# A change to a kernel

A Trainium2 kernel in raw Bass. Each change is traced through the code before it is run; then its result is given, and at the end why.

## The inputs

The reference program's inputs, by name, type and shape:

~~~text
L0_attn_x: float32 [16, 256, 128]
L0_attn_w_qkv: float32 [384, 128]
L0_attn_b_qkv: float32 [384]
L0_attn_w_o: float32 [128, 128]
L0_attn_b_o: float32 [128]
L0_ffn_Wqkv: float32 [384, 128]
L0_ffn_bqkv: float32 [384]
L0_ffn_Wo: float32 [128, 128]
L0_ffn_bo: float32 [128]
L0_ffn_g1: float32 [128]
L0_ffn_be1: float32 [128]
L0_ffn_g2: float32 [128]
L0_ffn_be2: float32 [128]
L0_ffn_Wg: float32 [8, 128]
L0_ffn_W1: float32 [8, 128, 512]
L0_ffn_b1: float32 [8, 512]
L0_ffn_W2: float32 [8, 512, 128]
L0_ffn_b2: float32 [8, 128]
~~~

## The kernel

This version passes the check below. Parts that the changes do not touch are left out, as marked.

~~~python
from contextlib import ExitStack
import concourse.bass as bass
from concourse import mybir
F32 = mybir.dt.float32
BF16 = mybir.dt.bfloat16
I32 = mybir.dt.int32
ALU = mybir.AluOpType
ACT = mybir.ActivationFunctionType
AX = mybir.AxisListType
P = 128
B1, L1 = 16, 256
H1, C1 = 16, 8
SCALE1 = 1.0 / float(P) ** 0.5
EPS = 1e-5
NT = B1 * L1 // P
HALF = 8
# ... lines 17 to 20 left out
def count(value):
    return max(value, 0) if isinstance(value, int) else value
def first_layer(nc, x, w_qkv, b_qkv, w_o, b_o, ident, identh, minus_half, xs, out, kept, loads2, loaded2, w, loads,
                loaded):
    with ExitStack() as ctx:
        def sb(name, shape, dt=F32):
            return ctx.enter_context(nc.sbuf_tensor(name, shape, dt))
        def pb(name, shape, dt=F32):
            return ctx.enter_context(nc.psum_tensor(name, shape, dt))
        def sem(name):
            return ctx.enter_context(nc.semaphore(name))
# ... lines 32 to 35 left out
        one = sb("one", [1, 1])
# ... lines 37 to 61 left out
        on = sb("on", [P, 8, 4, C1])
# ... lines 63 to 75 left out
        S = {n: sem(n) for n in names}
# ... lines 77 to 96 left out
        def keys(b, h, rows, cols):
            tile, at, i = place(h)
# ... lines 99 to 104 left out
        def queries(b, h, rows, cols):
            tile, at, _ = place(h)
            return q[at:at + rows, b % SLOTS, tile, cols]
        def query_part(b, h, rows, c):
            tile, at, _ = place(h)
# ... lines 110 to 112 left out
        def _(pe):
            T = nc.tensor
# ... lines 115 to 154 left out
            def scores_for_max(b, n):
                h = n ^ 2
                if n == 0:
                    pe.wait_ge(S["q_ok"], 4 * b + 4)
                    pe.wait_ge(S["k_ok"], 2 * b + 2)
# ... lines 160 to 241 left out
        def _(dve):
# ... lines 243 to 254 left out
            def residual(b):
# ... lines 256 to 258 left out
                V.tensor_tensor(out=r1[:, b % 2, :, :], in0=misc[:, 0:2 * P].rearrange("p (c d) -> p c d", c=2),
                                in1=xnb_all[:, 2 * b:2 * b + 2, :], op=ALU.add).then_inc(S["free"], 1)
# ... lines 261 to 264 left out
            def maxima(b, n):
                h = n ^ 2
                dve.wait_ge(S["a_full"], 16 * b + n + 1)
                if n % HALF == 0 and b >= 2:
                    dve.wait_ge(S["turned"], 2 * (b - 2) + n // HALF + 1)
                hf, at = h // HALF, h % HALF
                V.tensor_reduce(nmax[:, b % 2, hf, :, at],
                                psA[:, (16 * b + n) % 3, :].rearrange("p (c m) -> p c m", c=2),
                                AX.X, ALU.max, negate=True).then_inc(S["a_free"], 1)
# ... lines 274 to 334 left out
            dve.sem_inc(S["free"])
# ... lines 336 to 339 left out
            V.tensor_reduce(same32[:, :], ident[:, :].rearrange("p (g r) -> p r g", r=32), AX.X,
                            ALU.add).then_inc(S["m_step"], 1)
            dve.wait_ge(S["m_step"], 1)
            V.tensor_reduce(rows_of[:, :], same32[:, 0:24].rearrange("p (i c) -> p i c", c=C1), AX.X,
                            ALU.add).then_inc(S["m_step"], 1)
            dve.wait_ge(S["m_step"], 2)
            V.tensor_tensor(rows_of[:, :], rows_of[:, :], same32[:, 24:27], ALU.add).then_inc(S["m_step"], 1)
# ... lines 347 to 359 left out
        def _(act):
            A = nc.scalar
            def ready(*name):
                act.wait_ge(S["full"], turns[name] + 1)
            def turned_x(b):
# ... lines 365 to 367 left out
                A.activation(xnT[:, b % 2, :], misc[:, 0:L1], ACT.Copy).then_inc(S["free"], 1)
            def queries_in(b):
                ready("q", b)
                act.wait_ge(S["b_full"], count(16 * (b - SLOTS + 1)))
                for t in range(2):
                    last = A.activation(q[:, b % SLOTS, t, :], misc[:, t * L1:(t + 1) * L1], ACT.Identity,
                                        bias=b_cols[:, t:t + 1])
                    last.then_inc(S["q_ok"], 1)
                act.wait_ge(S["q_ok"], 4 * b + 2)
                act.sem_inc(S["free"])
            def queries_in_parts(b):
                act.wait_ge(S["q_ok"], 4 * b + 2)
                act.wait_ge(S["a_full"], count(16 * (b - 1)))
                for t in range(2):
                    A.activation(qp[:, b % 2, t, :].rearrange("p (c k r) -> p k c r", c=2, r=32),
                                 q[:, b % SLOTS, t, :].rearrange("p (k c r) -> p k c r", c=2, r=32),
                                 ACT.Copy).then_inc(S["q_ok"], 1)
            def keys_in(b):
# ... lines 386 to 388 left out
                for t in range(2):
                    A.activation(kraw[:, b % SLOTS, t, :], misc[:, t * L1:(t + 1) * L1], ACT.Identity,
                                 bias=b_cols[:, 2 + t:3 + t]).then_inc(S["k_ok"], 1)
                act.wait_ge(S["k_ok"], 2 * b + 2)
                act.sem_inc(S["free"])
            def values_in(b):
# ... lines 395 to 400 left out
                act.sem_inc(S["v_ok"])
            def heads(b):
# ... lines 403 to 405 left out
                A.activation(onT[:, :], onR[:, :], ACT.Identity, bias=b_cols[:, 4:5]).then_inc(S["onT_ok"], 1)
            def exponentials(b, h):
                act.wait_ge(S["b_full"], 16 * b + h + 1)
                if h % 4 == 0:
                    act.wait_ge(S["av_done"], count(4 * b + h // 4 - 1))
                A.activation(pr[:, h % PRING, :, :].rearrange("p c l -> p (c l)"), bank_of(b, h), ACT.Exp,
                             scale=SCALE1).then_inc(S["b_free"], 1)
# ... lines 413 to 453 left out
        def _(pool):
# ... lines 455 to 469 left out
            def ln_scale(kind, b, mv):
                step = f"ln{kind}_step"
                pool.wait_ge(S[f"aggr{kind}"], b + 1)
                G.tensor_scalar(ve[kind][:, :], mv[:, :, 1], EPS, None, ALU.add).then_inc(S[step], 1)
# ... lines 474 to 477 left out
            def norm_x(b):
                pool.wait_ge(S["xn_ok"], b)
                ln_scale(0, b, mv_x[:, 2 * b:2 * b + 2, :])
                if b >= 2:
                    pool.wait_ge(S["full"], turns[("xT", b - 2)] + 1)
                for c in range(2):
                    last = G.tensor_scalar(xn[:, b % 2, c, :], x_all[:, 2 * b + c, :], nm[0][:, c:c + 1],
                                           rs[0][:, c:c + 1], ALU.add, ALU.mult)
                last.then_inc(S["xn_ok"], 1)
            def add_bo(b):
                pool.wait_ge(S["xn_ok"], b + 1)
                G.tensor_tensor(xnb_all[:, 2 * b:2 * b + 2, :], xn[:, b % 2, :, :],
                                bo_row[:, :].unsqueeze(1).broadcast_to([P, 2, P]), ALU.add).then_inc(S["xnb_ok"], 1)
            def spread(b):
                pool.wait_ge(S["k_ok"], 2 * b + 2)
                pool.wait_ge(S["b_full"], count(16 * (b - SLOTS + 1)))
                G.tensor_tensor(km[:, b % SLOTS, :, :],
                                kraw[:, b % SLOTS, 0, :].unsqueeze(1).broadcast_to([P, 3, L1]),
                                rows_of[:, :].unsqueeze(2).broadcast_to([P, 3, L1]), ALU.mult).then_inc(S["km_ok"], 1)
            def add_attention(b):
# ... lines 498 to 503 left out
                G.tensor_tensor(x_all[:, 2 * b:2 * b + 2, :], nr[:, :, :], x_all[:, 2 * b:2 * b + 2, :],
                                ALU.add).then_inc(S["x1_ok"], 1)
# ... lines 506 to 522 left out
            def bias_sum(f):
                pool.wait_ge(S["part_ok"], f)
                pool.wait_ge(S["bias_ok"], f)
                G.tensor_tensor(w["bias"][:, :], w["bias"][:, :], w["part"][:, :], ALU.add).then_inc(S["bias_ok"], 1)
            def bias_rest():
                pool.wait_ge(S["bias_ok"], NF)
                G.tensor_tensor(w["bias"][0:1, :], w["bias"][0:1, :], w["b2r"][:, :], ALU.add)
# ... lines 530 to 535 left out
            pool.wait_ge(S["m_step"], 3)
# ... lines 537 to 553 left out
        def _(sp):
            def load_x(k):
                lo, hi = pieces[k]
                sp.dma_start(x_all[:, 2 * lo:2 * hi, :].rearrange("p (b c) d -> p b c d", c=2),
                             x_t[:, lo:hi, :, :]).then_inc(S[f"ld_x{k}"], 16)
            def max_rows(b, hf):
                sp.wait_ge(S["turned"], 2 * b + hf + 1)
                for at in range(HALF):
                    tile, row = ((0, 24), (0, 25), (0, 26), (1, 24))[2 * hf + at // 4]
                    row += 32 * (at % 4)
                    sp.dma_start(q[row:row + 1, b % SLOTS, tile, :], mT[at:P:16, hf, :]).then_inc(S[f"mrow{hf}"], 16)
# ... lines 565 to 603 left out
H2, C2 = 4, 32
S2 = B1
SCALE2 = 1.0 / float(C2) ** 0.5
NSTEP = NT // 2
NE, DF = 8, 512
# ... lines 609 to 611 left out
YROW = P + 16
NPAD = NE + NS - NT
CHUNK = 8
# ... lines 615 to 618 left out
def attention_parameters(nc, ctx, w):
    Wqkv, bqkv, Wo, bo, g1, be1, Wg = w
    u_nat = ctx.enter_context(nc.sbuf_tensor("u_nat", [P, 4, P], F32))
    wg_nat = ctx.enter_context(nc.sbuf_tensor("wg_nat", [NE, P], F32))
    u_col = ctx.enter_context(nc.sbuf_tensor("u_col", [P, 3], F32))
    rows = ctx.enter_context(nc.sbuf_tensor("rows", [P, 3, P], F32))
    loads = [(u_nat[:, 0:3, :], Wqkv.rearrange("(k p) d -> p k d", p=P)), (u_nat[:, 3, :], Wo), (wg_nat[:, :], Wg)]
    loads += [(u_col[:, k:k + 1], bqkv[k * P:(k + 1) * P].rearrange("(p o) -> p o", o=1)) for k in range(3)]
    loads += [(rows[:, k, :], row.partition_broadcast(P)) for k, row in enumerate((bo, g1, be1))]
    return (u_nat, wg_nat, u_col, rows), loads
def second_attention(nc, parameters, loaded2, loads2, ident, identh, minus_half, xs, y_all, logits, w, loaded, loads,
                     y_sorted, slots, slot_i, base, sorting, sent, zeros, pad_i, padded):
    u_nat, wg_nat, u_col, rows = parameters
    with ExitStack() as ctx:
        def sb(name, shape, dt=F32):
            return ctx.enter_context(nc.sbuf_tensor(name, shape, dt))
        def pb(name):
            return ctx.enter_context(nc.psum_tensor(name, [P, 512], F32))
        uT = sb("uT", [P, 4, P])
        wgT = sb("wgT", [P, NE])
        before = sb("before", [P, P])
# ... lines 640 to 644 left out
        mine = sb("mine", [P, CHUNK, NE])
# ... lines 646 to 651 left out
        more = sb("more", [P, NE, NT])
        ends = [sb(f"ends{k}", [P, NE // 2 + NE]) for k in range(2)]
        hop = sb("hop", [P, NE])
        hops = sb("hops", [P, NS, NE])
        row = sb("row", [P, NS])
        past = sb("past", [P, NS, NE])
# ... lines 658 to 664 stand in the diff
        ve_x, ve_y = sb("ve_x", [P, 2]), sb("ve_y", [P, 2])
# ... lines 666 to 672 stand in the diff
        nbias = sb("nbias", [P, 2, H2])
        den = sb("den", [P, 2, 2, H2])
        rden2 = sb("rden2", [P, 2, H2])
        prob = sb("prob", [P, 2, 2, H2, P])
        probT = sb("probT", [P, 2, 512])
        attT = sb("attT", [P, L1])
# ... lines 679 to 685 stand in the diff
        psS = [pb("psS0"), pb("psS1")]
# ... lines 687 to 696 stand in the diff
        def pipeline(iteration):
            def run():
                for t in range(NSTEP + 8):
                    iteration(t, t % 4)
            return run
        def late(t):
# ... lines 703 to 705 left out
        def _(pe):
            T = nc.tensor
            pe.wait_ge(loaded2, 16 * len(loads2))
            for k in range(4):
                last = T.transpose(psS[0][:, k * P:(k + 1) * P], u_nat[:, k, :], ident[:, :])
            last = T.transpose(psS[1][:, 0:NE], wg_nat[:, :], ident[0:NE, 0:NE])
            last.then_inc(S["wT_full"], 1)
            pe.wait_ge(S["wT_ok"], 2)
            def sums(k):
# ... lines 715 to 718 left out
                flat = mine[:, 0:CHUNKS[k][1], :].rearrange("p j e -> p (j e)")
                T.matmul(psAL[:, SUMS:SUMS + n], before[:, :], flat, start=True, stop=True)
                T.matmul(psAL[:, SUMS + n:SUMS + 2 * n], every[:, :], flat, start=True,
                         stop=True).then_inc(S["sums_full"], 1)
            def iteration(t, m):
                if has(t, 1):
                    pe.wait_ge(S["xy_read"], count(t))
                    pe.wait_ge(S["q_ok"], count(t - 1))
                    pe.wait_ge(S["k_ok"], count(t - 1))
                    for k in range(2):
                        last = T.matmul(psQK[:, k * L1:(k + 1) * L1], uT[:, k, :], xy[:, (m - 1) % 2, 0:L1],
                                        start=True, stop=True)
                    last.then_inc(S["qk_full"], 1)
                if has(t, 1) or has(t, 5):
                    pe.wait_ge(S["v2_ok"], count(min(t - 1, NSTEP) if isinstance(t, int) else t - 1))
                    pe.wait_ge(S["r2_ok"], count(t - 5))
                    if has(t, 1):
                        for c in range(2):
                            last = T.matmul(psVO[:, c * P:(c + 1) * P], xy[:, (m - 1) % 2, c * P:(c + 1) * P],
                                            uT[:, 2, :], start=True, stop=True)
                    if has(t, 5):
                        pe.wait_ge(S["att_ok"], count(t - 4))
                        for c in range(2):
                            last = T.matmul(psVO[:, (2 + c) * P:(3 + c) * P], attT[:, c * P:(c + 1) * P],
                                            uT[:, 3, :], start=True, stop=True)
                    last.then_inc(S["vo_full"], 1)
                if has(t, 2):
                    i, n = t - 2, (m - 2) % 2
# ... lines 747 to 760 stand in the diff
                        pe.wait_ge(S["xn2_ok"], count(t + 1))
                        for c in range(2):
                            last = T.transpose(psXY[:, c * P:(c + 1) * P], x2n[:, m % 2, c, :], ident[:, :])
# ... lines 764 to 770 stand in the diff
                    pe.wait_ge(S["att_ok"], count(min(t - 4, NSTEP) if isinstance(t, int) else t - 4))
                    pe.wait_ge(S["lg_ok"], count(t - 8))
                    pe.wait_ge(S["sums_read"], sum(at < t for at in SORT_AT))
                    if t in SORT_AT:
                        sums(SORT_AT[t])
                    if has(t, 4):
                        pe.wait_ge(S["pt_ok"], count(2 * (t - 4) + 2))
                        pe.wait_ge(S["v2_ok"], count(t - 3))
                        for c in range(2):
                            for h in range(H2):
                                last = T.matmul(psAL[C2 * h:C2 * h + C2, c * P:(c + 1) * P],
                                                v2[:, m % 4, c, C2 * h:C2 * h + C2],
                                                probT[:, c, h * P:(h + 1) * P], start=True, stop=True,
                                                tile_position=(0, C2 * h))
                    if has(t, 8):
                        pe.wait_ge(S["xy_read"], count(t))
                        for c in range(2):
                            last = T.matmul(psAL[:, L1 + NE * c:L1 + NE * (c + 1)],
# ... lines 789 to 791 left out
                if has(t, 3):
                    i = t - 3
                    for c in range(2):
                        pe.wait_ge(S["pn_ok"], count(2 * i + c + 1))
                        pe.wait_ge(S["pt_ok"], count(2 * (i - 1) + c + 1))
                        for h in range(H2):
                            last = T.transpose(psP[c][:, h * P:(h + 1) * P], prob[:, (m - 3) % 2, c, h, :],
                                               ident[:, :])
                        last.then_inc(S["pt_full"], 1)
# ... lines 801 to 803 left out
        @block.vector
        def _(dve):
            V = nc.vector
            dve.wait_ge(loaded2, 16 * len(loads2))
            def make_mask():
                V.tensor_reduce(same[:, :], ident[:, :].rearrange("p (s r) -> p r s", r=8), AX.X,
# ... lines 810 to 816 stand in the diff
                for c in range(2):
                    V.bn_stats(st_x[:, c, :], xs_flat[:, bass.ds(i * L1 + c * P, P)]).then_inc(S["xst"], 1)
                for c in range(2):
                    dve.wait_ge(S["xst"], count(2 * i + c + 1))
                    dve.sem_inc(S["passed"])
                    last = V.bn_aggr(mv_x[:, c, :], st_x[:, c, :])
                last.then_inc(S["xagg"], 1)
            def apply_x(i, n):
                dve.wait_ge(S["xrs_ok"], count(i + 1))
                dve.wait_ge(S["xnb2_ok"], count(i - 1))
                dve.wait_ge(S["xy_full"], count(i - 1))
                for c in range(2):
# ... lines 829 to 841 stand in the diff
            def sort_step(instruction):
                sorts[0] += 1
                instruction.then_inc(S["sorting"], 1)
                dve.wait_ge(S["sorting"], sorts[0])
            def mark(k):
                first, n = CHUNKS[k]
# ... lines 848 to 850 left out
                sort_step(V.tensor_reduce(best[:, 0:n], mine_of, AX.X, ALU.max))
                sort_step(V.tensor_tensor(hit[:, 0:n, :], mine_of, best[:, 0:n].unsqueeze(2).broadcast_to([P, n, NE]),
                                          ALU.is_ge))
                sort_step(V.tensor_tensor(ranked[:, 0:n, :], hit[:, 0:n, :],
                                          pref[:, :].unsqueeze(1).broadcast_to([P, n, NE]), ALU.mult))
                sort_step(V.tensor_reduce(best[:, 0:n], ranked[:, 0:n, :], AX.X, ALU.max))
                V.tensor_tensor(mine[:, 0:n, :], ranked[:, 0:n, :],
                                best[:, 0:n].unsqueeze(2).broadcast_to([P, n, NE]), ALU.is_equal
                                ).then_inc(S["mine_ok"], 1)
            def find(k):
# ... lines 861 to 865 left out
                for step in range(steps):
                    a, b = run[step % 2], run[1 - step % 2]
                    sort_step(V.tensor_tensor(b[:, Z:Z + n, :], a[:, Z:Z + n, :],
                                              a[:, Z - 2 ** step:Z + n - 2 ** step, :], ALU.add))
                upto = run[steps % 2]
                V.tensor_tensor(place[:, 0:n, :], psAL[:, SUMS:SUMS + n * NE].rearrange("p (j e) -> p j e", e=NE),
                                upto[:, Z - 1:Z - 1 + n, :], ALU.add).then_inc(S["sums_read"], 1)
                dve.wait_ge(S["sums_read"], k + 1)
                sort_step(V.tensor_tensor(place[:, 0:n, :], place[:, 0:n, :],
                                          base[:, :].unsqueeze(1).broadcast_to([P, n, NE]), ALU.add))
                V.tensor_tensor(base[:, :], base[:, :], upto[:, Z + n - 1, :], ALU.add).then_inc(S["base_ok"], 1)
                sort_step(V.tensor_tensor(place[:, 0:n, :], place[:, 0:n, :], mine[:, 0:n, :], ALU.mult))
                dve.wait_ge(S["base_ok"], k + 1)
                sort_step(V.tensor_reduce(slots[:, first:first + n], place[:, 0:n, :], AX.X, ALU.add))
                V.tensor_copy(slot_i[:, first:first + n], slots[:, first:first + n]).then_inc(S["slots_ok"], 1)
            def finish_y(i, n, t):
                dve.wait_ge(S["yln_step"], 3 * i + 2)
# ... lines 883 to 910 stand in the diff
                        V.tensor_tensor(out=prob[:, n, c, :, :], in0=prob[:, n, c, :, :],
                                        in1=rden2[:, c, :].unsqueeze(2).broadcast_to([P, H2, P]),
                                        op=ALU.mult).then_inc(S["pn_ok"], 1)
                if has(t, 2):
# ... lines 915 to 925 stand in the diff
                    i, n = t - 5, (m - 5) % 2
                    dve.wait_ge(S["vo_full"], count(t))
                    if has(t, 1):
                        dve.wait_ge(S["v2_ok"], count(t))
                    dve.wait_ge(S["y_ok"], count(i - 1))
                    dve.wait_ge(S["xnb2_ok"], count(i + 1))
                    V.tensor_tensor(out=r2[:, n, :, :], in0=psVO[:, L1:2 * L1].rearrange("p (c d) -> p c d", c=2),
                                    in1=y_all[:, bass.ds(i * 2, 2), 0:P], op=ALU.add).then_inc(S["r2_ok"], 1)
# ... lines 934 to 936 left out
                    for c in range(2):
                        dve.wait_ge(S["yst"], count(2 * i + c + 1))
                        dve.sem_inc(S["passed"])
                        last = V.bn_aggr(mv_y[:, n, c, :], st_y[:, c, :])
                    last.then_inc(S["yagg"], 1)
                if has(t, 8):
                    dve.wait_ge(S["al_full"], count(t - 3))
                    if has(t, 4):
                        dve.wait_ge(S["att_ok"], count(t - 3))
                    dve.sem_inc(S["passed"])
                    V.tensor_copy(logits[:, bass.ds((t - 8) * 2, 2), :],
# ... lines 948 to 965 left out
            step(V.tensor_tensor(more[:, :, :], total[:, :].unsqueeze(2).broadcast_to([P, NE, NT]),
                                 full[:, :].unsqueeze(1).broadcast_to([P, NE, NT]), ALU.is_gt))
            step(V.tensor_reduce(ends[0][:, Y:], more[:, :, :], AX.X, ALU.add))
            V.tensor_scalar(hop[:, :], ends[0][:, Y:], -float(P), float(REGION), ALU.mult, ALU.add)
            for k in range(3):
                a, b = ends[k % 2], ends[1 - k % 2]
                step(V.tensor_tensor(b[:, Y:], a[:, Y:], a[:, Y - 2 ** k:Y + NE - 2 ** k], ALU.add))
            end = ends[1]
            step(V.tensor_tensor(past[:, :, :], end[:, Y:].unsqueeze(1).broadcast_to([P, NS, NE]),
                                 number[:, 0:NS].unsqueeze(2).broadcast_to([P, NS, NE]), ALU.is_le))
            step(V.tensor_tensor(hops[:, :, :], past[:, :, :], hop[:, :].unsqueeze(1).broadcast_to([P, NS, NE]),
                                 ALU.mult))
            step(V.tensor_reduce(row[:, :], hops[:, :, :], AX.X, ALU.add))
            step(V.scalar_tensor_tensor(out=row[:, :], in0=number[:, 0:NS], scalar=float(P), in1=row[:, :],
                                        op0=ALU.mult, op1=ALU.add))
            V.tensor_copy(row_i[:, :], row[:, :]).then_inc(S["rows_ok"], 1)
            step(V.tensor_reduce(owner[:, :], past[:, :, :], AX.X, ALU.add))
# ... lines 983 to 985 left out
            V.tensor_scalar(b1_i[:, :], owner[:, :], float(DF // P), None, ALU.mult).then_inc(S["owner_ok"], 1)
        @block.scalar
        def _(act):
            A = nc.scalar
            act.wait_ge(loaded2, 16 * len(loads2))
# ... lines 991 to 1014 stand in the diff
                        act.wait_ge(S["pt_full"], count(2 * i + c + 1))
                        act.wait_ge(S["al_full"], count(i))
                        A.activation(probT[:, c, :], psP[c][:, :], ACT.Copy).then_inc(S["pt_ok"], 1)
                if has(t, 0) or has(t, 7):
                    act.wait_ge(S["xy_full"], count(t + 1))
                    act.wait_ge(S["vo_full"], count(min(t - 1, NSTEP) if isinstance(t, int) else t - 1))
                    act.wait_ge(S["al_full"], count(t - 4))
                    lo, hi = (0 if has(t, 0) else L1), (2 * L1 if has(t, 7) else L1)
                    A.activation(xy[:, m % 2, lo:hi], psXY[:, lo:hi], ACT.Copy).then_inc(S["xy_read"], 1)
                if has(t, 1):
                    act.wait_ge(S["vo_full"], count(t))
                    act.wait_ge(S["al_full"], count(t - 4))
                    A.activation(v2[:, (m - 1) % 4, :, :].rearrange("p c d -> p (c d)"), psVO[:, 0:L1],
                                 ACT.Copy).then_inc(S["v2_ok"], 1)
                if has(t, 2):
                    exponentials(t - 2, m % 2, 0)
                if has(t, 4):
                    act.wait_ge(S["al_full"], count(t - 3))
                    act.wait_ge(S["vo_full"], count(t))
                    A.activation(attT[:, :], psAL[:, 0:L1], ACT.Identity, bias=u_col[:, 2:3]
                                 ).then_inc(S["att_ok"], 1)
                if has(t, 2):
                    exponentials(t - 2, m % 2, 1)
# ... lines 1038 to 1040 left out
            for e in range(0, NE, 2):
                r = act.value_load(pad_i[0:1, e:e + 1], min_val=0, max_val=LAST_ROW - P)
                act.dma_start(y_sorted[bass.ds(r, P), :], zeros[:, e, :]).then_inc(padded, 16)
        @block.gpsimd
        def _(pool):
            G = nc.gpsimd
            pool.wait_ge(loaded2, 16 * len(loads2))
            def blank_rows():
                G.memset(zeros[:, :, :], 0.0).then_inc(S["ids_ok"], 1)
                pool.wait_ge(S["ids_ok"], 1)
                G.iota(zeros[:, :, P:P + 1].bitcast(I32), [[1, NPAD]], base=B1 * L1, channel_multiplier=NPAD
                       ).then_inc(S["zeros_ok"], 1)
            def token_numbers():
                G.memset(y_all[:, :, P:], 0.0).then_inc(S["ids_ok"], 1)
                pool.wait_ge(S["ids_ok"], 2)
                G.iota(y_all[:, :, P:P + 1].bitcast(I32), [[1, NT]], base=0, channel_multiplier=NT
                       ).then_inc(S["ids_ok"], 1)
                pool.wait_ge(S["ids_ok"], 3)
# ... lines 1059 to 1068 left out
            def scale_of(agg, step, i, mv, ve, nm, rs):
                pool.wait_ge(S[agg], count(i + 1))
                pool.sem_inc(S["passed"])
                G.tensor_scalar(ve[:, :], mv[:, :, 1], EPS, None, ALU.add).then_inc(S[step], 1)
# ... lines 1073 to 1075 left out
            def ready_x(i, n):
                scale_of("xagg", "xstep", i, mv_x, ve_x, nm_x, rs_x).then_inc(S["xrs_ok"], 1)
            def add_bo(i, n):
                pool.wait_ge(S["xn2_ok"], count(i + 1))
                G.tensor_tensor(y_all[:, bass.ds(i * 2, 2), 0:P], x2n[:, n, :, :],
                                rows[:, 0:1, :].broadcast_to([P, 2, P]), ALU.add).then_inc(S["xnb2_ok"], 1)
# ... lines 1082 to 1088 stand in the diff
            def finish_y(i, n, t):
                pool.wait_ge(S["yln_step"], 3 * i + 2)
# ... lines 1091 to 1105 stand in the diff
                    (blank_rows, token_numbers, sort_constants)[t - 1]()
                if isinstance(t, int) and t == 17:
                    for k in range(40):
                        G.memset(number[:, k:k + 1], float(k))
                    for e in range(NE):
                        last = G.memset(start[:, e:e + 1], float(e * REGION))
                    last.then_inc(S["start_ok"], 1)
                if has(t, 6):
                    i, n = t - 6, m % 2
                    if late(t):
                        pool.wait_ge(S["yln_step"], 3 * i)
                    scale_of("yagg", "ystep", i, mv_y[:, n, :, :], ve_y, nm_y, rs_y).then_inc(S["yln_step"], 1)
                    pool.wait_ge(S["yln_step"], 3 * i + 1)
                    pool.sem_inc(S["passed"])
                    for c in range(2):
                        last = G.tensor_scalar(yn[:, c, :], r2[:, n, c, :], nm_y[:, c:c + 1], rs_y[:, c:c + 1],
                                               ALU.add, ALU.mult)
# ... lines 1123 to 1128 stand in the diff
            send(len(CHUNKS) - 1, 0, CHUNKS[-1][1])
        @block.sync
        def _(sp):
            sp.wait_ge(S["zeros_ok"], 1)
            sp.dma_start(y_sorted[NE * REGION:LAST_ROW, :].rearrange("(p n) d -> p (n d)", p=P),
                         zeros[:, NE:, :].rearrange("p n d -> p (n d)")).then_inc(padded, 16)
            sp.wait_ge(S["pads_ok"], 1)
            for e in range(1, NE, 2):
                r = sp.value_load(pad_i[0:1, e:e + 1], min_val=0, max_val=LAST_ROW - P)
                sp.dma_start(y_sorted[bass.ds(r, P), :], zeros[:, e, :]).then_inc(padded, 16)
# ... lines 1139 to 1144 left out
def expert_weights(nc, ctx, w):
    W1, b1, W2, b2, g2, be2 = w
    t = {"w1": [P, NE * DF], "w2": [P, NF, NE * P], "b2r": [1, NE * P], "g2r": [P, P], "be2r": [P, P],
         "nb1T": [P, NE * NF], "b1T": [P, NE * NF], "bias": [P, NE * P], "part": [P, NE * P], "ones": [P, P]}
# ... lines 1149 to 1156 left out
def experts(nc, w, ident, kept, sorting, sent, padded, y_sorted, out):
    with ExitStack() as ctx:
        def sb(name, shape, dt=F32):
            return ctx.enter_context(nc.sbuf_tensor(name, shape, dt))
        def pb(name):
            return [ctx.enter_context(nc.psum_tensor(f"{name}{k}", [P, 512], F32)) for k in range(2)]
# ... lines 1163 to 1181 left out
        S = {n: ctx.enter_context(nc.semaphore("ex_" + n)) for n in names}
# ... lines 1183 to 1187 left out
        def at(t, lag):
# ... lines 1189 to 1195 left out
        def _(pe):
            T = nc.tensor
            def turn(t):
# ... lines 1199 to 1201 left out
                T.transpose(psT[t % 2][:, 0:P], ys[:, t % RING, 0:P], ident[:, :]).then_inc(S["t_full"], 1)
            def hidden(t):
# ... lines 1204 to 1207 left out
                for f in range(NF):
                    last = T.matmul(psH[t % 2][:, f * P:(f + 1) * P], own[:, t % 3, f * P:(f + 1) * P],
                                    yT[:, t % 3, :], start=True, stop=True)
                last.then_inc(S["h_full"], 1)
            def output(t):
# ... lines 1213 to 1219 left out
                T.matmul(to, w["ones"][:, :], w["bias"][:, bass.ds(e, P)], start=True, stop=False)
                for f in range(NF):
                    last = T.matmul(to, hT[:, t % 2, f, :], w["w2"][:, f, bass.ds(e, P)], start=False,
# ... lines 1223 to 1234 left out
        def _(dve):
# ... lines 1236 to 1244 left out
            def summed(g):
# ... lines 1246 to 1249 left out
                V.tensor_tensor(z0[:, g % 2, 0:n, :], psO[g % 2][:, 0:n * P].rearrange("p (k d) -> p k d", d=P),
                                ys[:, FIRST[g] % RING:FIRST[g] % RING + n, 0:P], ALU.add).then_inc(S["z0_ok"], 1)
# ... lines 1252 to 1308 left out
        def _(act):
            A = nc.scalar
            def fetch(t):
# ... lines 1312 to 1314 left out
                A.activation(own[:, t % 3, :], w["w1"][:, bass.ds(e, DF)], ACT.Copy).then_inc(S["own_ok"], 1)
            def turned(t):
# ... lines 1317 to 1319 left out
                A.activation(yT[:, t % 3, :], psT[t % 2][:, 0:P], ACT.Copy).then_inc(S["yT_ok"], 1)
# ... lines 1321 to 1327 left out
            def apply(kind, g, k, to, src):
                return A.activation(to, src, ACT.Identity, bias=nb[kind][:, g % 2, k:k + 1],
                                    scale=rs[kind][:, g % 2, k:k + 1])
# ... lines 1331 to 1374 left out
        def _(sp):
            sp.wait_ge(sent, 16 * NT)
            sp.wait_ge(padded, 16 * (NE + 1))
            for t in range(NS):
# ... lines 1379 to 1382 left out
                sp.dma_start(ys[:, t % RING, :], y_sorted[bass.ds(r, P), :]).then_inc(S[f"ys{t % RING}"], 16)
            for r in range(WRING):
                sp.wait_ge(S[f"put{r}"], 16 * len(range(r, NS, WRING)))
def build_program(nc, a, out):
    with ExitStack() as ctx:
        ident = ctx.enter_context(nc.sbuf_tensor("ident", [P, P], F32))
        identh = ctx.enter_context(nc.sbuf_tensor("identh", [P, P], BF16))
# ... lines 1390 to 1400 left out
        y_all = ctx.enter_context(nc.sbuf_tensor("y_all", [P, NT, YROW], F32))
# ... lines 1402 to 1427 left out
    for name, array in given.items():
# ... lines 1429 to 1435 left out
~~~

## The check

Each version is built for the chip and then run in the instruction-level simulator with its race detector on. The run must end, and the outputs must be finite and agree with the reference within bounds. A version can fail by a data race, a semaphore race, a deadlock, NaN or inf, wrong values, a read of memory that it has not written, or a refusal by the build. The simulator fills memory that was never written with NaN and refuses most reads of bytes that still belong to an earlier tile.

## Change 1, to the kernel above

~~~diff
--- before.py
+++ after.py
@@ -658,7 +658,7 @@
         owner = sb("owner", [P, NS])
         w1_i, w2_i, b1_i, row_i = sorting
         same = sb("same", [P, 8])
-        mask = sb("mask", [P, P], BF16)
+        mask = sb("mask", [P, 2 * P], BF16)
         x2n = sb("x2n", [P, 2, 2, P])
         st_x, st_y = sb("st_x", [P, 2, 6]), sb("st_y", [P, 2, 6])
         mv_x, mv_y = sb("mv_x", [P, 2, 2]), sb("mv_y", [P, 2, 2, 2])
@@ -666,7 +666,7 @@
         nm_x, nm_y = sb("nm_x", [P, 2]), sb("nm_y", [P, 2])
         rs_x, rs_y = sb("rs_x", [P, 2]), sb("rs_y", [P, 2])
         xy = sb("xy", [P, 2, 512])
-        qT2 = sb("qT2", [P, 2, H2, L1])
+        qT2 = sb("qT2", [P, 2, L1])
         kT2 = sb("kT2", [P, 2, L1])
         v2 = sb("v2", [P, 4, 2, P])
         nmax2 = sb("nmax2", [P, 2, H2])
@@ -679,7 +679,6 @@
         r2 = sb("r2", [P, 2, 2, P])
         yn = sb("yn", [P, 2, P])
         yg = sb("yg", [P, 2, P])
-        yout = sb("yout", [P, 2, 2, P])
         SUMS = L1 + 2 * NE
         xs_flat = xs[:, :, :].rearrange("p j d -> p (j d)")
         psXY, psQK, psVO, psAL = pb("psXY"), pb("psQK"), pb("psVO"), pb("psAL")
@@ -687,10 +686,10 @@
         psP = [pb("psP0"), pb("psP1")]
         names = ["passed", "wT_full", "wT_ok", "same_ok", "zeros_ok", "consts", "sorting", "mine_ok",
                  "sums_full", "sums_read", "base_ok", "slots_ok", "pads_ok", "tail", "start_ok", "owner_ok", "rows_ok",
-                 "q_zero", "mask_ok", "xst", "xagg", "xstep", "xrs_ok", "xn2_ok", "xnb2_ok", "xy_full", "xy_read",
+                 "mask_ok", "xst", "xagg", "xstep", "xrs_ok", "xn2_ok", "xnb2_ok", "xy_full", "xy_read",
                  "qk_full", "q_ok", "k_ok", "vo_full", "v2_ok", "r2_ok", "s_full", "m_step", "max_ok", "p_ok",
                  "rd_ok", "pn_ok", "pt_full", "pt_ok", "al_full", "att_ok", "lg_ok", "yst", "yagg", "ystep",
-                 "yln_step", "y_ok", "y_kept", "ids_ok"]
+                 "yln_step", "y_ok", "ids_ok"]
         S = {n: ctx.enter_context(nc.semaphore("l2_" + n)) for n in names}
         def has(t, lag):
             return not isinstance(t, int) or 0 <= t - lag < NSTEP
@@ -747,14 +746,21 @@
                     pe.wait_ge(S["mask_ok"], 1)
                     pe.wait_ge(S["q_ok"], count(i + 1))
                     pe.wait_ge(S["k_ok"], count(i + 1))
-                    for c in range(2):
-                        pe.wait_ge(S["p_ok"], count(8 * (i - 1) + 4 * c + 4))
-                        for h in range(H2):
-                            at = psS[c][:, h * P:(h + 1) * P]
-                            T.matmul(at, identh[:, :], mask[:, :], start=True, stop=False)
-                            last = T.matmul(at, qT2[:, n, h, c * P:(c + 1) * P],
-                                            kT2[:, n, c * P:(c + 1) * P], start=False, stop=True)
-                        last.then_inc(S["s_full"], 1)
+                    for pair in range(2):
+                        for s in range(2):
+                            if pair == 0:
+                                pe.wait_ge(S["p_ok"], count(8 * (i - 1) + 4 * s + 4))
+                            T.matmul(psS[s][:, 2 * pair * P:(2 * pair + 2) * P], identh[:, :], mask[:, :], start=True,
+                                     stop=False)
+                        for c in range(2):
+                            for s in range(2):
+                                h, u = 2 * pair + s, 2 * pair + c
+                                last = T.matmul(psS[s][:, u * P:(u + 1) * P],
+                                                qT2[C2 * h:C2 * h + C2, n, c * P:(c + 1) * P],
+                                                kT2[C2 * h:C2 * h + C2, n, c * P:(c + 1) * P], start=False,
+                                                stop=(c == 1))
+                                if u == H2 - 1:
+                                    last.then_inc(S["s_full"], 1)
                 if has(t, 0) or has(t, 7):
                     pe.wait_ge(S["xy_read"], count(t))
                     if has(t, 0):
@@ -764,7 +770,7 @@
                     if has(t, 7):
                         pe.wait_ge(S["y_ok"], count(t - 6))
                         for c in range(2):
-                            last = T.transpose(psXY[:, (2 + c) * P:(3 + c) * P], yout[:, (m - 7) % 2, c, :],
+                            last = T.transpose(psXY[:, (2 + c) * P:(3 + c) * P], y_all[:, 2 * (t - 7) + c, 0:P],
                                                ident[:, :])
                     last.then_inc(S["xy_full"], 1)
                 if has(t, 4) or has(t, 8):
@@ -810,7 +816,7 @@
                                 ALU.add).then_inc(S["same_ok"], 1)
                 dve.wait_ge(S["same_ok"], 1)
                 V.tensor_scalar(mask[:, :].rearrange("p (s r) -> p s r", r=8),
-                                same[:, :].unsqueeze(1).broadcast_to([P, S2, 8]), -1.0, 1e30, ALU.add,
+                                same[:, :].unsqueeze(1).broadcast_to([P, 2 * S2, 8]), -1.0, 1e30, ALU.add,
                                 ALU.mult).then_inc(S["mask_ok"], 1)
             def norm_x(i, n):
                 dve.wait_ge(S["xn2_ok"], count(i))
@@ -829,13 +835,13 @@
                     last = V.tensor_scalar(x2n[:, n, c, :], xs_flat[:, bass.ds(i * L1 + c * P, P)],
                                            nm_x[:, c:c + 1], rs_x[:, c:c + 1], ALU.add, ALU.mult)
                 last.then_inc(S["xn2_ok"], 1)
-            def maxima(i, c):
-                dve.wait_ge(S["s_full"], count(2 * i + c + 1))
-                V.tensor_reduce(nmax2[:, c, :], psS[c][:, :].rearrange("p (h k) -> p h k", h=H2), AX.X,
+            def maxima(i, s):
+                dve.wait_ge(S["s_full"], count(2 * i + s + 1))
+                V.tensor_reduce(nmax2[:, s, :], psS[s][:, :].rearrange("p (u k) -> p u k", u=H2), AX.X,
                                 ALU.max, negate=True).then_inc(S["m_step"], 1)
-                dve.wait_ge(S["m_step"], count(2 * i + c + 1))
-                dve.wait_ge(S["p_ok"], count(8 * (i - 1) + 4 * c + 4))
-                V.tensor_scalar(nbias[:, c, :], nmax2[:, c, :], SCALE2, None,
+                dve.wait_ge(S["m_step"], count(2 * i + s + 1))
+                dve.wait_ge(S["p_ok"], count(8 * (i - 1) + 4 * s + 4))
+                V.tensor_scalar(nbias[:, s, :], nmax2[:, s, :], SCALE2, None,
                                 ALU.mult).then_inc(S["max_ok"], 1)
             Z = CHUNK // 2
             sorts = [0]
@@ -883,28 +889,22 @@
                 V.tensor_tensor(yg[:, :, :], yn[:, :, :], rows[:, 1:2, :].broadcast_to([P, 2, P]),
                                 ALU.mult).then_inc(S["yln_step"], 1)
                 dve.wait_ge(S["yln_step"], 3 * i + 3)
-                dve.wait_ge(S["xy_full"], t)
-                dve.wait_ge(S["y_kept"], count(i - 1))
-                V.tensor_tensor(yout[:, n, :, :], yg[:, :, :], rows[:, 2:3, :].broadcast_to([P, 2, P]),
+                V.tensor_tensor(y_all[:, 2 * i:2 * i + 2, 0:P], yg[:, :, :], rows[:, 2:3, :].broadcast_to([P, 2, P]),
                                 ALU.add).then_inc(S["y_ok"], 1)
             def iteration(t, m):
                 if t in SORT_AT:
                     mark(SORT_AT[t])
-                if has(t, 0):
-                    norm_x(t, m % 2)
-                if isinstance(t, int) and t == 0:
+                if t == 0:
+                    norm_x(0, 0)
                     make_mask()
-                if has(t, 1):
-                    dve.wait_ge(S["qk_full"], count(t))
-                    dve.wait_ge(S["s_full"], count(2 * (t - 1) - 2))
-                    V.tensor_scalar(kT2[:, (m - 1) % 2, :], psQK[:, L1:2 * L1], u_col[:, 1:2], None,
-                                    ALU.add).then_inc(S["k_ok"], 1)
                 if has(t, 0):
                     apply_x(t, m % 2)
+                if has(t + 1, 0):
+                    norm_x(t + 1, (m + 1) % 2)
                 if has(t, 3):
                     i, n = t - 3, (m - 3) % 2
                     for c in range(2):
-                        dve.wait_ge(S["p_ok"], count(8 * i + 4 * c + 4))
+                        dve.wait_ge(S["p_ok"], count(8 * i + 8))
                         dve.wait_ge(S["pn_ok"], count(2 * (i - 1) + c + 1))
                         V.reciprocal(rden2[:, c, :], den[:, n, c, :]).then_inc(S["rd_ok"], 1)
                         dve.wait_ge(S["rd_ok"], count(2 * i + c + 1))
@@ -915,11 +915,6 @@
                     maxima(t - 2, 0)
                 if has(t, 2):
                     maxima(t - 2, 1)
-                if has(t, 7):
-                    i, n = t - 7, (m - 7) % 2
-                    dve.wait_ge(S["y_ok"], count(i + 1))
-                    dve.sem_inc(S["passed"])
-                    V.tensor_copy(y_all[:, bass.ds(i * 2, 2), 0:P], yout[:, n, :, :]).then_inc(S["y_kept"], 1)
                 if late(t) and has(t, 6):
                     finish_y(t - 6, m % 2, t)
                 if has(t, 5):
@@ -991,24 +986,22 @@
             act.wait_ge(S["wT_full"], 1)
             A.activation(uT[:, :, :].rearrange("p k d -> p (k d)"), psS[0][:, :], ACT.Copy).then_inc(S["wT_ok"], 1)
             A.activation(wgT[:, :], psS[1][:, 0:NE], ACT.Copy).then_inc(S["wT_ok"], 1)
-            def exponentials(i, n, c):
-                act.wait_ge(S["max_ok"], count(2 * i + c + 1))
-                act.wait_ge(S["pt_full"], count(2 * (i - 2) + c + 1))
-                for h in range(H2):
-                    A.activation(prob[:, n, c, h, :], psS[c][:, h * P:(h + 1) * P], ACT.Exp,
-                                 bias=nbias[:, c, h:h + 1], scale=SCALE2,
+            def exponentials(i, n, s):
+                act.wait_ge(S["max_ok"], count(2 * i + s + 1))
+                act.wait_ge(S["pt_full"], count(2 * (i - 2) + 2))
+                for u in range(H2):
+                    h, c = u // 2 * 2 + s, u % 2
+                    A.activation(prob[:, n, c, h, :], psS[s][:, u * P:(u + 1) * P], ACT.Exp,
+                                 bias=nbias[:, s, u:u + 1], scale=SCALE2,
                                  accum_out=den[:, n, c, h:h + 1]).then_inc(S["p_ok"], 1)
             def iteration(t, m):
                 if has(t, 1):
-                    act.wait_ge(S["q_zero"], 1)
                     act.wait_ge(S["qk_full"], count(t))
                     act.wait_ge(S["s_full"], count(2 * (t - 1) - 2))
-                    act.wait_ge(S["k_ok"], count(t))
-                    for h in range(H2):
-                        mine = slice(C2 * h, C2 * h + C2)
-                        last = A.activation(qT2[mine, (m - 1) % 2, h, :], psQK[mine, 0:L1], ACT.Identity,
-                                            bias=u_col[mine, 0:1])
-                    last.then_inc(S["q_ok"], 1)
+                    A.activation(qT2[:, (m - 1) % 2, :], psQK[:, 0:L1], ACT.Identity,
+                                 bias=u_col[:, 0:1]).then_inc(S["q_ok"], 1)
+                    A.activation(kT2[:, (m - 1) % 2, :], psQK[:, L1:2 * L1], ACT.Identity,
+                                 bias=u_col[:, 1:2]).then_inc(S["k_ok"], 1)
                 if has(t, 4):
                     i = t - 4
                     for c in range(2):
@@ -1082,7 +1075,7 @@
             def send(k, first, n):
                 lo, size = CHUNKS[k]
                 pool.wait_ge(S["slots_ok"], k + 1)
-                pool.wait_ge(S["y_kept"], (lo + size) // 2)
+                pool.wait_ge(S["y_ok"], (lo + size) // 2)
                 for j in range(lo + first, lo + first + n):
                     G.indirect_dma_start(y_sorted, bass.IndirectOffsetOnAxis(slot_i[:, j:j + 1], 0), y_all[:, j, :],
                                          None).then_inc(sent, 16)
@@ -1091,15 +1084,11 @@
                 G.tensor_tensor(yg[:, :, :], yn[:, :, :], rows[:, 1:2, :].broadcast_to([P, 2, P]),
                                 ALU.mult).then_inc(S["yln_step"], 1)
                 pool.wait_ge(S["yln_step"], 3 * i + 3)
-                pool.wait_ge(S["xy_full"], t)
-                pool.wait_ge(S["y_kept"], count(i - 1))
-                G.tensor_tensor(yout[:, n, :, :], yg[:, :, :], rows[:, 2:3, :].broadcast_to([P, 2, P]),
+                G.tensor_tensor(y_all[:, 2 * i:2 * i + 2, 0:P], yg[:, :, :], rows[:, 2:3, :].broadcast_to([P, 2, P]),
                                 ALU.add).then_inc(S["y_ok"], 1)
             def iteration(t, m):
-                if has(t, 0):
-                    ready_x(t, m % 2)
-                if isinstance(t, int) and t == 0:
-                    G.memset(qT2[:, :, :, :], 0.0).then_inc(S["q_zero"], 1)
+                if t == 0:
+                    ready_x(0, 0)
                 if has(t, 0):
                     add_bo(t, m % 2)
                 if isinstance(t, int) and 1 <= t <= 3:
@@ -1123,6 +1112,8 @@
                     last.then_inc(S["yln_step"], 1)
                     if not late(t):
                         finish_y(i, n, t)
+                if has(t + 1, 0):
+                    ready_x(t + 1, (m + 1) % 2)
                 if t in SEND_AT:
                     send(*SEND_AT[t])
             pipeline(iteration)()
~~~

### Trace

1. The diff in order.
 - `mask` becomes [P, 256] BF16, `qT2` becomes [P, 2, L1], `yout` goes.
 - Semaphores `q_zero` and `y_kept` go.
 - PE scores: `psS[s]` holds heads of parity s, slot u = 2*pair + c, with K = 32 operands.
 - PE transpose for lag 7 reads `y_all`.
 - `make_mask` writes 2*S2 groups; `maxima` is indexed by s.
 - `finish_y` (DVE and Pool) writes `y_all`; its waits on `xy_full` and `y_kept` go.
 - DVE: `norm_x(t + 1)` runs after `apply_x(t)`; the kT2 write and the lag 7 copy go; the lag 3 wait becomes 8*i+8.
 - ACT: `exponentials` by s, writes both qT2 and kT2.
 - Pool: `send` waits `y_ok`; the memset goes; `ready_x(t + 1)` comes late.

2. Mask shape. `same[p, r]` is 1 where p % 8 == r. Broadcasting 32 groups of 8 fills exactly 256 columns, with period 8, so each 128-column half is the old mask. `identh` as stationary gives out[m, n] = mask[m, n]. N = 256 fp32 is 1 KiB, inside one bank. Sizes agree; qT2 shrinks from 8192 to 2048 bytes, so space is no question.

3. Accumulation flags. Does the second start=True damage pair 0? For psS[0]: mask writes columns 0:256 with start, head 0 adds at u=0 and u=1; then pair 1's mask starts at 256:512 and head 2 adds at u=2 and u=3. The Trainium skill's PSUM page says a starting matmul clears the written bits of the whole bank but not data. Both pair 0 adds are finished in issue order by then, and nothing adds to columns 0:256 again. Columns 256:512 have their bits set by the mask before u=2 and u=3. The stop comes at c == 1, the last add in each opened group. The flags hold.

4. Row tiles. Two row tiles of one tiling mode writing one bank and quadrant at once collide. Bank psS[0] gets row tile 0 in pair 0 and row tile 2 in pair 1; psS[1] gets 1 and 3. Inside a pair each bank has one row tile. Between the pairs stands a full 128-row mask matmul into each bank, which needs every row group, including the one still running. No two disjoint row tiles meet in one bank.

5. Operand legality. Both operands start at partition 32*h, h = 0..3, with 32 rows, and the output starts at 0. The Trainium skill's TensorE page puts the row tile at the operand start, 0/32/64/96. No `tile_position` is given here, whereas the attention-value matmul names one for its column tile. Whether the builder infers row 96 is not printed; the operand itself is legal for the chip. This stays a residue.

6. `s_full`. The increment is at u == 3: pair 1, c 1, s 0 then s 1, two per step. For i = 0: value 1 after psS[0] is complete, value 2 after psS[1]. `maxima(0, 0)` waits 1, `maxima(0, 1)` waits 2. While DVE reads psS[0], PE writes psS[1], a different bank. For i = 1, PE waits `p_ok` 4 before psS[0] and 8 before psS[1]; ACT has finished the four reads of each by those values.

7. Index map. ACT: u = 3, s = 1 gives h = 3, c = 1; PE wrote u = 3 in psS[1] from pair 1, c = 1, h = 3. u = 1, s = 0 gives h 0, c 1; PE agrees. `nbias[:, s, u]` comes from `nmax2[:, s, u]`. `den` and `prob` use [c, h], as DVE reads them. DVE now waits all eight `p_ok` before either c, which is needed since each s fills both c. Reuse of prob[n]: ACT waits `pt_full` 2(i-2)+2, both c of step i-2, and that also follows the reciprocal reading `den`.

8. qT2 and kT2. ACT at t waits `qk_full` t and `s_full` 2t-4, which covers all reads of step t-3, the last user of slot (t-1)%2. PE at t waits `q_ok` and `k_ok` t-1 before rewriting psQK. Both readers of psQK are now ACT, so no bank conflict between engines. Every partition of both tensors is written, so the dropped memset leaves no unwritten byte.

9. norm_x shift. t = 0: DVE norm_x(0), mask, apply_x(0) waits `xrs_ok` 1 from Pool's `ready_x(0, 0)`, its first action. Then norm_x(1) waits `xn2_ok` 1. Pool's ready_x(1) waits `xagg` 2, which follows apply_x(0), so nm_x and rs_x are free; mv_x was read before `xrs_ok` 1. Middle t = 8: Pool must pass scale_of for y step 2, made by DVE at t = 7, before ready_x(9); DVE needs that only at t = 9. Last: t = 14 does norm_x(15); t = 15 tests 16 < 16, false. No cycle. In the late steps Pool waits `yln_step` 3i, which after the first of them comes from DVE's previous iteration.

10. y_all in place. Step i: Pool writes it by add_bo, DVE reads it into r2, then `yagg` leads to Pool's scale and `yln_step`, then finish_y overwrites. The read comes before the chain. PE at t = i+7 waits `y_ok` i+1; its index uses an int t. The number columns P: are not touched. No later writer exists. `send` waits `y_ok` (lo+size)//2, two columns per step, so all its rows are final.

11. Handover of `y_ok` and `yg`. The removed copy waited `y_ok` on DVE, which ordered DVE's first finish_y after Pool's last. Can DVE overwrite `yg` while Pool's add(i-1) reads it, or can its `y_ok` increment overtake? DVE waits `yln_step` 3i+2; its last increment is on Pool's `yn` tensor_scalar, queued after Pool's add. The skill's GPSIMD page has each core take the next instruction only after its share of the former, and completion needs all eight cores, so that increment implies the add is complete. Its `y_ok` increment is therefore earlier than DVE's. `late` itself is left out; the passing wait on 3*i only in late steps fits a single switch from Pool to DVE.

12. Other waits that went with removed blocks. DVE lost `qk_full` and `s_full`; maxima, r2 and apply_x each have their own `s_full`, `vo_full`, `xy_full` waits. The `xy_full` wait in finish_y protected only `yout`.

13. Weighing. No printed line gives a certain fault. The riskiest new access is the in-place `y_all` write at the Pool to DVE handover, closed by `dve.wait_ge(S["yln_step"], 3 * i + 2)`. The second is the set of 32-row matmuls, closed by the full-row mask matmul between pairs; only the builder's handling of start 96 is open. The forecast is a pass.

Verdict before the run: it passes the check (chance of passing: 77 in 100).

### Result

The version failed with a data race.

~~~text
PsumBankConflict: PSUM bank conflict (core 0): PE WRITE(psS0) and the earlier PE WRITE(psS0) both use PSUM bank 4, partitions 0-31, and nothing orders them: the earlier instruction is PE instruction #1727 and engine PE is only synchronized with PE instructions through #1718. PSUM collision: two Tensor Engine matmuls from different row tiles (stationary operands at SBUF partitions 0 and 64, tiling mode 32x128) write the same PSUM bank quadrant (partitions 0-127 and 0-127) without ordering. The PE array runs different row tiles of one tiling mode concurrently; on trn2 this is NRT error 1004 (PSUM_COLLISION) at 4 or more fp32 columns per matmul and silently wrong sums at 1-2 columns.
Prior Instruction I-5823 :  PE Matmult out=[dt.float32@psS0_set+128:[[512, 128], [1, 128]]] in=[dt.float32@kT2_set+128:[[512, 32], [1, 128]], dt.float32@qT2_set+128:[[512, 32], [1, 128]]] start_tensor_calc=False stop_tensor_calc=True tile_size=(32, 128) tile_position=(0, 0) 
Current Instruction I-5827 :  PE Matmult out=[dt.float32@psS0_set+256:[[512, 128], [1, 128]]] in=[dt.float32@kT2_set+32768:[[512, 32], [1, 128]], dt.float32@qT2_set+32768:[[512, 32], [1, 128]]] start_tensor_calc=False stop_tensor_calc=False tile_size=(32, 128) tile_position=(64, 0) 
~~~

## Trying a fix

Both instructions in the message are PE score matmuls into psS0. The prior one, I-5823, writes from element 128 at tile_position (0, 0): pair 0, s 0, c 1, so u 1 and head 0. The current one, I-5827, writes from element 256 at (64, 0): pair 1, c 0, so u 2 and head 2. The new K = 32 slices `qT2[C2 * h:C2 * h + C2, ...]` and `kT2[...]` give heads 0 and 2 different row tiles in one bank; psS1 has the same slip with heads 1 and 3. Step 4 trusted the mask matmul between them, but it carries no wait, and PE is synchronized only through #1718. Pair 1 must wait for completion of pair 0. Across steps `p_ok` already orders each bank, so one wait between the pairs keeps layout and banks.

~~~diff
--- before.py
+++ after.py
@@ -690,5 +690,5 @@
                  "qk_full", "q_ok", "k_ok", "vo_full", "v2_ok", "r2_ok", "s_full", "m_step", "max_ok", "p_ok",
                  "rd_ok", "pn_ok", "pt_full", "pt_ok", "al_full", "att_ok", "lg_ok", "yst", "yagg", "ystep",
-                 "yln_step", "y_ok", "ids_ok"]
+                 "yln_step", "y_ok", "ids_ok", "pair_ok"]
         S = {n: ctx.enter_context(nc.semaphore("l2_" + n)) for n in names}
         def has(t, lag):
@@ -748,4 +748,6 @@
                     pe.wait_ge(S["k_ok"], count(i + 1))
                     for pair in range(2):
+                        if pair == 1:
+                            pe.wait_ge(S["pair_ok"], count(2 * i + 2))
                         for s in range(2):
                             if pair == 0:
@@ -760,4 +762,6 @@
                                                 kT2[C2 * h:C2 * h + C2, n, c * P:(c + 1) * P], start=False,
                                                 stop=(c == 1))
+                                if u == 1:
+                                    last.then_inc(S["pair_ok"], 1)
                                 if u == H2 - 1:
                                     last.then_inc(S["s_full"], 1)
~~~

The u 1 matmuls of both banks increment `pair_ok`, two per step, and PE waits for 2 * i + 2 before pair 1, so tiles 0 and 1 are complete before 2 and 3 write. The counted increments stand before the wait in PE's own order, and later ones follow it: no deadlock and no semaphore race. One semaphore is added where two went. The remaining risk is a fault that the first stop hid, such as stop at c 1 only or the `y_all` handover. Chance of passing: 80 in 100.

The patched version passed the check.

The pass confirms that waiting for both u 1 matmuls closes the reported conflict, and that no second fault stood behind it. The patch cures the fault and keeps the 32-row layout; it was not run on a chip. The wait stands before pair 1's masks, so it also holds back two full-row matmuls that the first run had let through. Placing it after the masks would order the head matmuls as well.

## Why change 1 failed

The Trainium skill's PSUM page quotes the rule: different row tiles may not access one PSUM bank at the same time, and software must synchronize them. Disjoint columns do not help. Before the change, zero-padded `qT2[:, n, h, ...]` gave each score matmul all 128 rows, so the score matmuls used no separate row tiles. The collision is reported for concurrent row tiles; whether the full-row masks in between keep them apart on a chip was not run.

The trace in hindsight. Step 4 went wrong. It found the right banks and the right row tiles, then closed on "a full 128-row mask matmul into each bank, which needs every row group". It took issue position, plus an assumed drain between tiling modes, for ordering. The printed loop shows `pe.wait_ge(S["p_ok"], ...)` only under `if pair == 0:` and increments only at `u == H2 - 1`, which is reached in pair 1 alone, so no semaphore could tell PE that pair 0 was finished.

Step 5's open point is settled: the message prints `tile_position=(64, 0)` for an operand at partition 64, and the patched version passes with the head 3 operand at 96. Step 13 repeats step 4's claim as the closing line for its second risk.

To carry over. When zero-padded full-row matmuls become 32-row slices, list for each PSUM bank quadrant the row tiles of one tiling mode that write it, and require a completion wait or an explicit drain between different ones; another matmul issued in between is neither for the checker.
